# PSUM bank rotation of the down-projection steps, the waits ahead of the next batch's first query products, and setup-block semaphores

A Trainium2 kernel in raw Bass, reviewed for correctness before it was run.

## The reference

~~~python
import numpy as np
import jax
import jax.numpy as jnp
def _softmax(x, axis=-1):
    return jax.nn.softmax(x, axis=axis)
def _gelu(x):
    return jax.nn.gelu(x, approximate=True)
def _silu(x):
    return jax.nn.silu(x)
def _sigmoid(x):
    return jax.nn.sigmoid(x)
def _layernorm(x, axis=-1, eps=1e-05):
    m = jnp.mean(x, axis=axis, keepdims=True)
    v = jnp.var(x, axis=axis, keepdims=True)
    return (x - m) / jnp.sqrt(v + eps)
def _scatter_add(tgt, idx, src, axis=0):
    return tgt.at[idx].add(src)
def _segment_sum(src, seg, n):
    return jax.ops.segment_sum(src, seg, n)
kernel_name = 'mk_macaron_d1_jaxref_r8_affb2e'
def setup_inputs(seed: int=0):
    np.random.seed(seed)
    _w = jnp.asarray
    def _L0_attn_setup():
        import jax, jax.numpy as jnp
        import numpy as np
        B, S, D = (1, 256, 512)
        H = 32
        QL = 192
        KVL = 64
        DN = 128
        DR = 64
        DV = 128
        BASE = 10000.0
        FACTOR = 40.0
        BFAST, BSLOW = (32.0, 1.0)
        OLD_CTX = 4096.0
        MSCALE = 1.0
        def _yarn_inv_freq():
            freqs = 1.0 / BASE ** (jnp.arange(0, DR, 2, dtype=jnp.float32) / DR)
            wavelengths = 2.0 * jnp.pi / freqs
            ramp = jnp.clip((wavelengths / OLD_CTX - BSLOW) / (BFAST - BSLOW), 0.0, 1.0)
            scale = 1.0 - ramp + ramp * FACTOR
            return (freqs / scale, MSCALE)
        def _apply_rope(x, inv_freq, mscale):
            seq = x.shape[-2]
            pos = jnp.arange(seq, dtype=jnp.float32)
            f = jnp.concatenate([pos[:, None] * inv_freq[None, :]] * 2, axis=-1)
            cos = jnp.cos(f) * mscale
            sin = jnp.sin(f) * mscale
            half = DR // 2
            x1, x2 = (x[..., :half], x[..., half:])
            c1, c2 = (cos[:, :half], cos[:, half:])
            s2 = sin[:, half:]
            return jnp.concatenate([x1 * c1 - x2 * s2, x1 * s2 + x2 * c2], axis=-1)
        key = jax.random.key(seed)
        ks = jax.random.split(key, 10)
        def glorot(k, shape):
            lim = np.sqrt(6.0 / (shape[0] + shape[1])).astype(np.float32)
            return jax.random.uniform(k, shape, jnp.float32, -lim, lim)
        return {'hidden_states': jax.random.normal(ks[0], (B, S, D), jnp.float32), 'w_q_down': glorot(ks[1], (D, QL)), 'w_q_up_nope': glorot(ks[2], (QL, H * DN)), 'w_q_up_rope': glorot(ks[3], (QL, H * DR)), 'w_kv_down': glorot(ks[4], (D, KVL)), 'w_k_rope': glorot(ks[5], (D, DR)), 'w_uk': glorot(ks[6], (H * DN, KVL)), 'w_uv': glorot(ks[7], (H * DV, KVL)), 'w_out': glorot(ks[8], (H * DV, D))}
    _L0_attn_in = _L0_attn_setup()
    def _L0_ffn_setup():
        import jax, jax.numpy as jnp
        import numpy as np
        SCALING = 16.0 / 8.0
        GAMMA = 1.0
        EPS = 1e-12
        key = jax.random.key(seed)
        ks = jax.random.split(key, 8)
        B, T, H, O = (4, 256, 512, 512)
        E_tot, E_act, r = (16, 4, 8)
        return {'x': jax.random.normal(ks[0], (B, T, H), jnp.float32), 'W_base': jax.random.normal(ks[1], (O, H), jnp.float32) * 0.02, 'b_base': jax.random.normal(ks[2], (O,), jnp.float32) * 0.02, 'lora_A': jax.random.normal(ks[3], (E_tot, r, H), jnp.float32) * 0.02, 'lora_B': jax.random.normal(ks[4], (E_tot, O, r), jnp.float32) * 0.02, 'router_W': jax.random.normal(ks[5], (E_tot, H), jnp.float32) * 0.02, 'router_b': jax.random.normal(ks[6], (E_tot,), jnp.float32) * 0.02, 'domain_prior': jax.random.uniform(ks[7], (E_tot,), jnp.float32), 'active': jnp.arange(E_act, dtype=jnp.int32)}
    _L0_ffn_in = _L0_ffn_setup()
    _d = {'L0_attn_hidden_states': _L0_attn_in['hidden_states'], 'L0_attn_w_q_down': _L0_attn_in['w_q_down'], 'L0_attn_w_q_up_nope': _L0_attn_in['w_q_up_nope'], 'L0_attn_w_q_up_rope': _L0_attn_in['w_q_up_rope'], 'L0_attn_w_kv_down': _L0_attn_in['w_kv_down'], 'L0_attn_w_k_rope': _L0_attn_in['w_k_rope'], 'L0_attn_w_uk': _L0_attn_in['w_uk'], 'L0_attn_w_uv': _L0_attn_in['w_uv'], 'L0_attn_w_out': _L0_attn_in['w_out'], 'L0_ffn_W_base': _L0_ffn_in['W_base'], 'L0_ffn_b_base': _L0_ffn_in['b_base'], 'L0_ffn_lora_A': _L0_ffn_in['lora_A'], 'L0_ffn_lora_B': _L0_ffn_in['lora_B'], 'L0_ffn_router_W': _L0_ffn_in['router_W'], 'L0_ffn_router_b': _L0_ffn_in['router_b'], 'L0_ffn_domain_prior': _L0_ffn_in['domain_prior'], 'L0_ffn_active': _L0_ffn_in['active']}
    _x0 = _d['L0_attn_hidden_states']
    _d['L0_attn_hidden_states'] = jax.random.normal(jax.random.fold_in(jax.random.key(seed), 1), (4, 512, 512), dtype=_x0.dtype)
    del _x0
    return _d
def reference(L0_attn_hidden_states, L0_attn_w_q_down, L0_attn_w_q_up_nope, L0_attn_w_q_up_rope, L0_attn_w_kv_down, L0_attn_w_k_rope, L0_attn_w_uk, L0_attn_w_uv, L0_attn_w_out, L0_ffn_W_base, L0_ffn_b_base, L0_ffn_lora_A, L0_ffn_lora_B, L0_ffn_router_W, L0_ffn_router_b, L0_ffn_domain_prior, L0_ffn_active):
    def _L0_attn_ref(hidden_states, w_q_down, w_q_up_nope, w_q_up_rope, w_kv_down, w_k_rope, w_uk, w_uv, w_out):
        import jax, jax.numpy as jnp
        import numpy as np
        B, S, D = (1, 256, 512)
        H = 32
        QL = 192
        KVL = 64
        DN = 128
        DR = 64
        DV = 128
        BASE = 10000.0
        FACTOR = 40.0
        BFAST, BSLOW = (32.0, 1.0)
        OLD_CTX = 4096.0
        MSCALE = 1.0
        def _yarn_inv_freq():
            freqs = 1.0 / BASE ** (jnp.arange(0, DR, 2, dtype=jnp.float32) / DR)
            wavelengths = 2.0 * jnp.pi / freqs
            ramp = jnp.clip((wavelengths / OLD_CTX - BSLOW) / (BFAST - BSLOW), 0.0, 1.0)
            scale = 1.0 - ramp + ramp * FACTOR
            return (freqs / scale, MSCALE)
        def _apply_rope(x, inv_freq, mscale):
            seq = x.shape[-2]
            pos = jnp.arange(seq, dtype=jnp.float32)
            f = jnp.concatenate([pos[:, None] * inv_freq[None, :]] * 2, axis=-1)
            cos = jnp.cos(f) * mscale
            sin = jnp.sin(f) * mscale
            half = DR // 2
            x1, x2 = (x[..., :half], x[..., half:])
            c1, c2 = (cos[:, :half], cos[:, half:])
            s2 = sin[:, half:]
            return jnp.concatenate([x1 * c1 - x2 * s2, x1 * s2 + x2 * c2], axis=-1)
        b, s, _ = hidden_states.shape
        c_q = hidden_states @ w_q_down
        q_nope = (c_q @ w_q_up_nope).reshape(b, s, H, DN).transpose(0, 2, 1, 3)
        q_rope = (c_q @ w_q_up_rope).reshape(b, s, H, DR).transpose(0, 2, 1, 3)
        c_kv = hidden_states @ w_kv_down
        k_rope = (hidden_states @ w_k_rope)[:, None]
        inv_freq, mscale = _yarn_inv_freq()
        q_rope = _apply_rope(q_rope, inv_freq, mscale)
        k_rope = _apply_rope(k_rope, inv_freq, mscale)
        wuk = w_uk.reshape(H, DN, KVL)
        q_lat = jnp.einsum('bhsd,hdr->bhsr', q_nope, wuk)
        scores = jnp.einsum('bhsr,btr->bhst', q_lat, c_kv) + jnp.einsum('bhsd,btd->bhst', q_rope, k_rope[:, 0])
        scores = scores / jnp.sqrt(jnp.float32(DN + DR))
        causal = jnp.tril(jnp.ones((s, s), dtype=bool))
        scores = jnp.where(causal, scores, jnp.finfo(scores.dtype).min)
        probs = jax.nn.softmax(scores, axis=-1)
        out_lat = jnp.einsum('bhst,btr->bhsr', probs, c_kv)
        wuv = w_uv.reshape(H, DV, KVL)
        out = jnp.einsum('bhsr,hdr->bhsd', out_lat, wuv)
        out = out.transpose(0, 2, 1, 3).reshape(b, s, H * DV)
        return out @ w_out
    def _L0_ffn_ref(x, W_base, b_base, lora_A, lora_B, router_W, router_b, domain_prior, active):
        import jax, jax.numpy as jnp
        import numpy as np
        SCALING = 16.0 / 8.0
        GAMMA = 1.0
        EPS = 1e-12
        y = jnp.einsum('bth,oh->bto', x, W_base) + b_base
        A = lora_A[active]
        Bm = lora_B[active]
        z = jnp.einsum('bth,erh->bter', x, A)
        contribs = jnp.einsum('bter,eor->bteo', z, Bm) * SCALING
        logits = jnp.einsum('bth,eh->bte', x, router_W) + router_b
        logits = logits[..., active]
        prior = domain_prior[active]
        alpha = jax.nn.softmax(jnp.log(prior + EPS) + logits / GAMMA, axis=-1)
        return y + jnp.einsum('bteo,bte->bto', contribs, alpha)
    x = L0_attn_hidden_states
    x = x + 0.5 * _L0_ffn_ref(_layernorm(x, axis=-1), L0_ffn_W_base, L0_ffn_b_base, L0_ffn_lora_A, L0_ffn_lora_B, L0_ffn_router_W, L0_ffn_router_b, L0_ffn_domain_prior, L0_ffn_active)
    x = x + _L0_attn_ref(_layernorm(x, axis=-1), L0_attn_w_q_down, L0_attn_w_q_up_nope, L0_attn_w_q_up_rope, L0_attn_w_kv_down, L0_attn_w_k_rope, L0_attn_w_uk, L0_attn_w_uv, L0_attn_w_out)
    x = x + 0.5 * _L0_ffn_ref(_layernorm(x, axis=-1), L0_ffn_W_base, L0_ffn_b_base, L0_ffn_lora_A, L0_ffn_lora_B, L0_ffn_router_W, L0_ffn_router_b, L0_ffn_domain_prior, L0_ffn_active)
    return x
_drawn_inputs = setup_inputs
def setup_inputs(seed=0):
    import zlib
    import numpy as np
    out = dict(_drawn_inputs(seed))
    spreads = {}
    factors = {'L0_attn_w_q_down': 4.698,
     'L0_attn_w_q_up_nope': 8.0,
     'L0_attn_w_q_up_rope': 4.882,
     'L0_attn_w_k_rope': 4.86,
     'L0_attn_w_uk': 8.0,
     'L0_ffn_b_base': 3.144,
     'L0_ffn_router_W': 6.679,
     'L0_ffn_router_b': 184.647,
     'L0_ffn_domain_prior': 200.0}
    for name, (base, spread) in spreads.items():
        noise = np.random.default_rng([zlib.crc32(name.encode()), seed]).standard_normal(out[name].shape)
        drawn = base * np.exp(spread * noise) if base else spread * noise
        out[name] = jnp.asarray(drawn.astype(out[name].dtype))
    for name, factor in factors.items():
        out[name] = (out[name] * factor).astype(out[name].dtype)
    return out
~~~

## The kernel before

This version passed the check below.

Parts that the change does not touch are left out, as marked.

~~~python
from contextlib import ExitStack
import numpy as np
import concourse.bass as bass
from concourse import mybir
F32 = mybir.dt.float32
F32R = mybir.dt.float32r
BF16 = mybir.dt.bfloat16
I32 = mybir.dt.int32
ALU = mybir.AluOpType
ACT = mybir.ActivationFunctionType
AX = mybir.AxisListType.X
P = 128
NB, S, D = 4, 512, 512
ST = S // P
KC = D // P
H = 32
QL, KVL, DN, DR, DV = 192, 64, 128, 64, 128
HD = KVL + DR
HALF = DR // 2
NE, R = 4, 8
NZ = NE * R
EPS_LN = 1e-5
EPS_PRIOR = 1e-12
LORA_SCALE = 16.0 / 8.0
SCORE_SCALE = float(np.float32(1.0) / np.sqrt(np.float32(DN + DR)))
MASKED = -1e30
PAIRS = H // 2
STEPS = 3 * ST
FIRST, DOWN = ST, 2 * ST
OH = D // 2
W0 = OH + NZ + NE
WB = W0 + OH
DC = QL + KVL + DR
UNITS = 5
BODY_PAIRS = 4
BODY = UNITS * BODY_PAIRS
BODIES = PAIRS // BODY_PAIRS
MEMBERS = (
# ... lines 39 to 44 left out
RING = 4
T_LAG = 3
PV_SLOT = {1: 0, 3: 1, 4: 2}
PV_GROUP = (0, 0, 1, 1, 2)
OUT_SLOT = {1: 0, 2: 1, 3: 2, 4: 3}
TAIL = UNITS + 1
ACT_BANKS = (0, 2, 4)
ACT_COPIES = (1, 1, 2, 2, 3)
DVE_COPIES = (0, 1, 1, 2, 2)
_INS = ["L0_attn_hidden_states", "L0_attn_w_q_down", "L0_attn_w_q_up_nope", "L0_attn_w_q_up_rope",
# ... lines 55 to 67 left out
def build(nc, hidden, w_q_down, w_q_up_nope, w_q_up_rope, w_kv_down, w_k_rope, w_uk, w_uv, w_out,
          W_base, b_base, lora_A, lora_B, router_W, router_b, domain_prior, active,
          rope_cos, rope_sin, out):
    with ExitStack() as ctx:
        def sem(name):
            return ctx.enter_context(nc.semaphore(name))
# ... lines 74 to 161 left out
        fold_staging = [after_scores[0]]
        wout_nat = [place(f"wout_nat{i}", [P, 4, D], F32, fold_staging) for i in range(2)]
        x_next = place("x_next", [P, ST, D], F32, after_scores)
        Y = [ctx.enter_context(nc.psum_tensor(f"Y{i}", [P, 2, 512], F32)) for i in range(2)]
        XZ = [ctx.enter_context(nc.psum_tensor(f"XZ{i}", [P, 2, 512], F32)) for i in range(2)]
        X, Z = [xz[:, 0, :] for xz in XZ], [xz[:, 1, :] for xz in XZ]
        score_ps, probT_ps = X, Z
        o_ps, out_ps, q_ps, qT_ps = Y[0][:, 0, :], Y[0][:, 1, :], Y[1][:, 0, :], Y[1][:, 1, :]
        weights_ps = (Z[0], Y[1][:, 1, :])
        nopeTa_ps, nopeTb_ps, fold_banks = (X[0], Y[0][:, 0, :]), (X[1], Y[0][:, 1, :]), (Z[1], Y[1][:, 0, :])
        last_out_ps = (Y[0][:, 1, :], Y[1][:, 0, :], Y[1][:, 1, :], Y[0][:, 0, :])
        def f32(t):
            return t.bitcast(F32)
        active_in, x_in = sem("active_in"), [sem(f"x_in{t}") for t in range(ST)]
        tables_in, ffn_in, gather_in = sem("tables_in"), sem("ffn_in"), sem("gather_in")
        down_in, rope_in, uk_in = sem("down_in"), sem("rope_in"), sem("uk_in")
        nope_in = [sem(f"nope_in{i}") for i in range(2)]
        out_in = [sem(f"out_in{i}") for i in range(2)]
        ident_set, masks_set, up_zeroed = sem("ident_set"), sem("masks_set"), sem("up_zeroed")
        up_filled = sem("up_filled")
        baseT_ps, base_hi, base_lo = sem("baseT_ps"), sem("base_hi"), sem("base_lo")
        loraT_ps, lora_hi_set, lora_lo_set = sem("loraT_ps"), sem("lora_hi_set"), sem("lora_lo_set")
        upT_ps, up_hi, up_lo = sem("upT_ps"), sem("up_hi"), sem("up_lo")
        prior_eps, prior_ln, prior_done = sem("prior_eps"), sem("prior_ln"), sem("prior_done")
        down_hi_set, rope_hi_set, side_lo_set = sem("down_hi_set"), sem("rope_hi_set"), sem("side_lo_set")
        nopeT_ps, nopeTa_set, nopeTb_set = sem("nopeT_ps"), sem("nopeTa_set"), sem("nopeTb_set")
        fold_ps, fold_hi, fold_lo = sem("fold_ps"), sem("fold_hi"), sem("fold_lo")
        outw_ps, outw_hi, outw_lo = sem("outw_ps"), sem("outw_hi"), sem("outw_lo")
        stats_set = sem("stats_set")
        G4 = H // 4
        GATHERED = 5 * NE + 1
        def loop(eng, start, end):
            return nc.Fori(start, end, engines=(eng.engine,), hint_back_edge=True)
        def rounds(eng, n, body):
            body(0)
            with loop(eng, 1, n) as i:
                body(i)
        def pipelined(eng, opening, body, between):
            opening()
            body(0)
            between()
            with loop(eng, 1, G4 // 2 - 1) as i:
                body(i)
            body(G4 // 2 - 1)
        def final(g):
            return isinstance(g, int) and g == G4 - 1
        def first(i):
            return isinstance(i, int) and i == 0
        with nc.Block() as block:
            @block.sync
            def _(sp):
# ... lines 213 to 216 left out
                for e in range(NE):
# ... lines 218 to 221 left out
                    sp.dma_start(up_b[:, :, e, :],
                                 lora_B[bass.ds(a, 1), :, :].rearrange("e (c p) r -> p (e c) r", p=P)
                                 ).then_inc(gather_in, 16)
                    sp.dma_start(router_row[:, e:e + 1],
                                 router_b[bass.ds(a, 1)].unsqueeze(0).broadcast_to([P, 1])).then_inc(gather_in, 16)
                    sp.dma_start(prior_raw[:, e:e + 1],
                                 domain_prior[bass.ds(a, 1)].unsqueeze(0).broadcast_to([P, 1])).then_inc(gather_in, 16)
                for t in range(ST):
                    sp.dma_start(x_sb[:, t, :], hidden[0, t * P:(t + 1) * P, :]).then_inc(x_in[t], 16)
            @block.gpsimd
            def _(pool):
                pool.memset(ident[:], 0.0).then_inc(ident_set, 1)
                pool.memset(causal[:], 0.0).then_inc(ident_set, 1)
                pool.memset(ones, 1.0)
                pool.memset(eps, EPS_LN)
                pool.memset(minus_half, -0.5)
                pool.memset(three_halves, 1.5)
                pool.memset(up_nat[:], 0.0).then_inc(up_zeroed, 1)
                pool.wait_ge(ident_set, 2)
                pool.affine_select(out=ident[:], in_=ident[:], compare_op=ALU.not_equal, fill=1.0, base=0,
                                   pattern=[[-1, P]], channel_multiplier=1).then_inc(ident_set, 1)
                pool.affine_select(out=causal[:], in_=causal[:], compare_op=ALU.is_ge, fill=MASKED, base=0,
                                   pattern=[[-1, P]], channel_multiplier=1).then_inc(masks_set, 1)
                pool.wait_ge(ident_set, 3)
                pool.tensor_copy(ident_bf[:], ident[:]).then_inc(masks_set, 1)
                pool.wait_ge(rope_hi_set, 1)
                nc.gpsimd.tensor_tensor(wq1_lo[:, :, KVL:HD], rope_a[:], f32(wq1_hi[:, :, KVL:HD]),
                                        ALU.subtract).then_inc(side_lo_set, 1)
                pool.wait_ge(down_hi_set, 1)
                nc.gpsimd.tensor_tensor(wd_lo[:], down_nat[:], f32(wd_hi[:]), ALU.subtract)
            @block.scalar
            def _(act):
                act.dma_start(wbase_nat[:], W_base.rearrange("(c p) h -> p c h", p=P)).then_inc(ffn_in, 16)
                act.dma_start(uk_sb[:], w_uk.rearrange("(h d) r -> d h r", d=DN)).then_inc(uk_in, 16)
                for half in range(2):
                    if half:
                        act.dma_start(rope_a[:], w_q_up_rope[0:P, :].rearrange("q (h d) -> q h d", d=DR)).then_inc(rope_in, 16)
                        for j in range(2):
                            act.dma_start(rope_bb[64 * j:64 * j + 64, :, :],
                                          w_q_up_rope[P:QL, :].rearrange("q (h d) -> q h d", d=DR)).then_inc(rope_in, 16)
                    heads, cols = slice(16 * half, 16 * half + 16), slice(16 * half * DN, 16 * (half + 1) * DN)
                    act.dma_start(nope_a[:, heads, :], w_q_up_nope[0:P, cols]
                                  .rearrange("q (h d) -> q h d", d=DN)).then_inc(nope_in[half], 16)
                    act.dma_start(nope_b[:, heads, :], w_q_up_nope[P:QL, cols]
                                  .rearrange("q (h d) -> q h d", d=DN)).then_inc(nope_in[half], 16)
                for c in range(KC):
# ... lines 268 to 277 left out
                def rotary_hi():
                    act.wait_ge(rope_in, 48)
                    nc.scalar.activation(wq2[:, :, KVL:HD], rope_bb[:], ACT.Copy)
                    nc.scalar.activation(wq1_hi[:, :, KVL:HD], rope_a[:], ACT.Copy).then_inc(rope_hi_set, 1)
                def nopeTa_copy(g, j):
                    act.wait_ge(nopeT_ps, g + 1)
# ... lines 284 to 296 left out
                pipelined(act, lambda: nopeTa_copy(0, 0), query_hi, rotary_hi)
                act.wait_ge(prior_eps, 1)
                nc.scalar.activation(prior_row, prior_raw[:], ACT.Ln).then_inc(prior_ln, 1)
                act.wait_ge(down_in, 48)
                nc.scalar.activation(wd_hi[:], down_nat[:], ACT.Copy).then_inc(down_hi_set, 1)
                act.wait_ge(loraT_ps, 1)
                nc.scalar.activation(wb_hi[:, :, OH:W0], weights_ps[1][:, 0:KC * (NZ + NE)].rearrange("p (c n) -> p c n", c=KC),
                                     ACT.Copy).then_inc(lora_hi_set, 1)
                act.wait_ge(upT_ps, 1)
                nc.scalar.activation(lora_up[:], weights_ps[0], ACT.Copy).then_inc(up_hi, 1)
            @block.tensor
            def _(pe):
                pe.wait_ge(ident_set, 3)
                pe.wait_ge(ffn_in, 16)
                for c in range(KC):
# ... lines 312 to 356 left out
                for c in range(KC):
                    last = nc.tensor.transpose(weights_ps[1][:, c * (NZ + NE):(c + 1) * (NZ + NE)],
                                               lora_nat[:, c * P:(c + 1) * P], ident[0:NZ + NE, 0:NZ + NE])
                last.then_inc(loraT_ps, 1)
                pe.wait_ge(up_filled, 1)
                for o in range(KC):
                    last = nc.tensor.transpose(weights_ps[0][:, o * P:(o + 1) * P], up_nat[:, o, :], ident[:])
                last.then_inc(upT_ps, 1)
            @block.vector
            def _(dve):
                nc.vector.memset(f32(cq_lo[64:P, 1, :]), 0.0)
                for c in range(KC):
# ... lines 369 to 371 left out
                    nc.vector.tensor_tensor(wb_lo[:, c, W0:WB], weights_ps[c % 2][:, OH:D], f32(wb_hi[:, c, W0:WB]),
                                            ALU.subtract).then_inc(base_lo, 1)
                def rotary_lo():
                    dve.wait_ge(rope_hi_set, 1)
                    nc.vector.tensor_tensor(wq2[64:P, :, KVL:HD], rope_bb[64:P, :, :], f32(wq2[64:P, :, KVL:HD]), ALU.subtract)
                def nopeTb_copy(g, j):
                    dve.wait_ge(nopeT_ps, g + 1)
                    nc.vector.tensor_copy(nopeT_b[j][:], nopeTb_ps[j][:, 0:256].rearrange("p (h q) -> p h q", h=4)
                                          ).then_inc(nopeTb_set, 1)
                def query_lo(i):
                    for j in range(2):
# ... lines 383 to 387 left out
                        nc.vector.tensor_tensor(wq1_lo[:, heads, 0:KVL],
                                                fold_banks[j][:, 0:256].rearrange("p (h r) -> p h r", h=4),
                                                f32(wq1_hi[:, heads, 0:KVL]), ALU.subtract)
                        nc.vector.tensor_tensor(wq2[64:P, heads, 0:KVL],
                                                fold_banks[j][64:P, 256:512].rearrange("p (h r) -> p h r", h=4),
                                                f32(wq2[64:P, heads, 0:KVL]), ALU.subtract).then_inc(fold_lo, 1)
                pipelined(dve, lambda: nopeTb_copy(0, 0), query_lo, rotary_lo)
                dve.wait_ge(tables_in, 32)
                dve.wait_ge(gather_in, 16 * GATHERED)
                dve.wait_ge(up_zeroed, 1)
                for j in range(2):
                    nc.vector.tensor_copy(up_nat[:, :, 64 * j:64 * j + NZ], up_b[:].rearrange("p c e r -> p c (e r)"))
                    last = nc.vector.tensor_copy(up_nat[:, :, 64 * j + NZ:64 * j + NZ + 1], bias_nat[:].unsqueeze(2))
                last.then_inc(up_filled, 1)
                nc.vector.tensor_scalar(prior_raw[:], prior_raw[:], EPS_PRIOR, None, ALU.add).then_inc(prior_eps, 1)
                for t in range(ST):
                    dve.wait_ge(x_in[t], 16)
                    nc.vector.bn_stats(stats[:, t, :], x_sb[:, t, :]).then_inc(stats_set, 1)
                dve.wait_ge(lora_hi_set, 1)
                nc.vector.tensor_tensor(wb_lo[:, :, OH:W0], weights_ps[1][:, 0:KC * (NZ + NE)]
                                        .rearrange("p (c n) -> p c n", c=KC), f32(wb_hi[:, :, OH:W0]),
                                        ALU.subtract).then_inc(lora_lo_set, 1)
                dve.wait_ge(up_hi, 1)
                nc.vector.tensor_tensor(lora_up[64:P, :], weights_ps[0][64:P, :], f32(lora_up[64:P, :]),
                                        ALU.subtract).then_inc(up_lo, 1)
                dve.wait_ge(prior_ln, 1)
                nc.vector.tensor_tensor(prior_row, prior_row, router_row[:], ALU.add).then_inc(prior_done, 1)
        xn_set = sem("xn_set")
        var_set, eps_added, rough_set = sem("var_set"), sem("eps_added"), sem("rough_set")
        newton_set, rstd_set = sem("newton_set"), sem("rstd_set")
        down_newton_set, down_rstd_set = sem("down_newton_set"), sem("down_rstd_set")
        xT_ps, xT_hi_set, xT_lo_set = sem("xT_ps"), sem("xT_hi_set"), sem("xT_lo_set")
        z_ps, logit_set, max_set, logit_exp_set = sem("z_ps"), sem("logit_set"), sem("max_set"), sem("logit_exp_set")
        sum_inv_set, alpha_set, za_set = sem("sum_inv_set"), sem("alpha_set"), sem("za_set")
        zT_ps, zT_hi_set, zT_lo_set = sem("zT_ps"), sem("zT_hi_set"), sem("zT_lo_set")
        y_done, x_updated, z_static = sem("y_done"), sem("x_updated"), sem("z_static")
        x_out = [sem(f"x_out{t}") for t in range(ST)]
        down_ps, down_set, k_cos_set, k_rot_set = sem("down_ps"), sem("down_set"), sem("k_cos_set"), sem("k_rot_set")
        ckT_ps, ckT_hi, ckT_lo = sem("ckT_ps"), sem("ckT_hi"), sem("ckT_lo")
        scores_ps, neg_max_set, prob_set = sem("scores_ps"), sem("neg_max_set"), sem("prob_set")
        inv_sum_set, prob_scaled, probT_done = sem("inv_sum_set"), sem("prob_scaled"), sem("probT_done")
        probT_by_act, probT_by_dve = sem("probT_by_act"), sem("probT_by_dve")
        pv_done = sem("pv_done")
        oT_hi_set, oT_lo_set = sem("oT_hi_set"), sem("oT_lo_set")
        q_done, q_lat_set, q_rot_set, q_tok_set = sem("q_done"), sem("q_lat_set"), sem("q_rot_set"), sem("q_tok_set")
        qT_done, qT_hi_set, qT_lo_set = sem("qT_done"), sem("qT_hi_set"), sem("qT_lo_set")
        y_ps, y_added = sem("y_ps"), sem("y_added")
        GROUPS_0, GROUPS = 1 + ST, 3 + ST
        def banks_of(s, opening=False):
            if opening:
                return (Y[1], XZ[1])[s % 2]
            if s >= DOWN:
                return (Y[0], XZ[1], Y[1], Y[0])[s - DOWN]
            return (XZ[1], Y[1], Y[0])[s % 3]
        def attention(b, slot_work, tail):
            for u in range(BODY):
                slot_work(0, u)
            with loop(b[1], 1, BODIES - 1) as g:
                for u in range(BODY):
                    slot_work(g, u)
            for u in range(BODY + tail):
                slot_work(BODIES - 1, u)
        def known(g, u, least):
            return not isinstance(g, int) or BODY * g + u >= least
        def within(g, u, most):
            return not isinstance(g, int) or BODY * g + u <= most
        def output_index(g, p):
            return (BODY_PAIRS // 2) * g + (p - 3) // 2
        def copy_probT(eng, do, b, g, v):
            pair = 16 * b + BODY_PAIRS * g + v // UNITS
            eng.wait_ge(probT_done, 80 * b + BODY * g + v + 1)
# ... lines 459 to 465 left out
        SLOTS = UNITS * PAIRS
        LAST_PAIR = PAIRS - 1
        with nc.Block() as block:
            @block.sync
            def _(sp):
                def sequence(b, last):
# ... lines 472 to 476 left out
                    for t in range(ST):
                        sp.wait_ge(x_updated, 8 * b + 4 + t + 1)
                        sp.dma_start(out[bass.ds(b, 1), t * P:(t + 1) * P, :].rearrange("a p d -> (a p) d"),
                                     x_sb[:, t, :]).then_inc(x_out[t], 16)
# ... lines 481 to 496 left out
            @block.gpsimd
            def _(pool):
                def z_constants():
                    for i in range(2):
# ... lines 501 to 505 left out
                def rough_deviations(group, s, n):
                    pool.wait_ge(var_set, group + 1)
                    nc.gpsimd.tensor_tensor(var_eps[:, s:s + n], moments[:, s:s + n, 1],
                                            eps.broadcast_to([P, n]), ALU.add).then_inc(eps_added, 1)
                    pool.wait_ge(eps_added, group + 1)
                    nc.gpsimd.tensor_tensor(rough[:, s:s + n], var_eps[:, s:s + n],
                                            minus_half.broadcast_to([P, n]), ALU.pow).then_inc(rough_set, 1)
                def down_deviations(b, s):
                    d, at = 4 * (b + 1) + s - DOWN, slice(s, s + 1)
                    group = GROUPS_0 + GROUPS * (b + 1) - ST + s - DOWN
                    rough_deviations(group, s, 1)
                    pool.wait_ge(rough_set, group + 1)
                    nc.gpsimd.tensor_tensor(newton[:, at], rough[:, at], rough[:, at], ALU.mult).then_inc(down_newton_set, 1)
                    pool.wait_ge(down_newton_set, 4 * d + 1)
                    nc.gpsimd.tensor_tensor(newton[:, at], newton[:, at], var_eps[:, at], ALU.mult).then_inc(down_newton_set, 1)
                    pool.wait_ge(down_newton_set, 4 * d + 2)
                    nc.gpsimd.tensor_tensor(newton[:, at], newton[:, at], minus_half, ALU.mult).then_inc(down_newton_set, 1)
                    pool.wait_ge(down_newton_set, 4 * d + 3)
                    nc.gpsimd.tensor_tensor(newton[:, at], newton[:, at], three_halves, ALU.add).then_inc(down_newton_set, 1)
                    pool.wait_ge(down_newton_set, 4 * d + 4)
                    nc.gpsimd.tensor_tensor(rstd[:, at], newton[:, at], rough[:, at], ALU.mult).then_inc(down_rstd_set, 1)
                def halves(b, n, half):
                    m = 32 * b + 2 * n + half
                    pool.wait_ge(q_rot_set, m + 1)
                    rot = q_tok[:, :, :, KVL:HD].rearrange("p t h (k f) -> p (t h) k f", k=2)
                    nc.gpsimd.tensor_tensor(rot, rot, q_sin[:, :, ::-1, :], ALU.add).then_inc(q_tok_set, 1)
                def steps(b, start, end):
                    group = GROUPS_0 + GROUPS * b
                    if end > FIRST:
                        rough_deviations(group if start == 0 else 0, FIRST, ST)
                    if start == 0:
                        rough_deviations(group + (1 if end > FIRST else 0), 0, 2)
                        pool.wait_ge(y_ps, 32 * b + 29)
                    z_constants()
                    if start == 0:
# ... lines 541 to 546 left out
                def attend(b):
                    def work(g, u):
                        if u % UNITS in (0, 2) and within(g, u, UNITS * LAST_PAIR - 1):
                            halves(b, BODY_PAIRS * g + u // UNITS + 1, (u % UNITS) // 2)
                        if within(g, u, SLOTS - 1):
                            n = 80 * b + BODY * g + u
                            pool.wait_ge(inv_sum_set, n + 1)
                            for m, (_, i, c) in enumerate(MEMBERS[u % UNITS]):
                                w = (i + 1) * P
# ... lines 556 to 558 left out
                            last.then_inc(prob_scaled, 1)
                    attention((b, pool), work, 0)
                steps(-1, FIRST, STEPS)
                with loop(pool, 0, NB - 1) as b:
                    attend(b)
                    steps(b, 0, STEPS)
                attend(NB - 1)
                steps(NB - 1, 0, FIRST)
            @block.tensor
            def _(pe):
                def transpose_x(b, s):
                    pe.wait_ge(xn_set, 12 * b + 8 + s + 1)
                    for c in range(KC):
                        last = nc.tensor.transpose(X[0][:, c * P:(c + 1) * P],
                                                   xn[s % 2][:, c * P:(c + 1) * P], ident[:])
                    last.then_inc(xT_ps, 1)
                def wait_for_products(b, s, start):
                    m, updated, down = 12 * b + 8 + s, 8 * b + 4, 4 * (b + 1)
                    if start == FIRST:
                        if start + 2 <= s < DOWN + 2:
                            pe.wait_ge(x_updated, updated + s - 1)
                        elif s >= DOWN + 2:
                            pe.wait_ge(ckT_hi, down + s - DOWN - 1)
                            pe.wait_ge(ckT_lo, down + s - DOWN - 1)
                    elif start == 0 and s in (1, 2):
                        pe.wait_ge(y_added, 32 * b + 30 + s)
                    elif start + 3 <= s < DOWN + 3:
                        pe.wait_ge(x_updated, updated + min(s - 2, DOWN))
                    elif s == DOWN + 3:
                        pe.wait_ge(ckT_hi, down + 1)
                        pe.wait_ge(ckT_lo, down + 1)
                    pe.wait_ge(xT_hi_set, m + 1)
                    pe.wait_ge(xT_lo_set, m + 1)
                def ffn_products(b, s, half):
                    a, z = ((0, W0), (W0, WB))[half]
                    for c in range(KC):
                        for j, (xt, w) in enumerate(((xT_hi, wb_hi), (xT_hi, wb_lo), (xT_lo, wb_hi))):
                            last = nc.tensor.matmul(banks_of(s, first(b + 1))[:, half, 0:z - a], xt[s % 2][:, c, :], w[:, c, a:z],
                                                    start=(c == 0 and j == 0), stop=(c == KC - 1 and j == 2))
                    if half == 0:
                        last.then_inc(z_ps, 1)
                def down_products(b, s, half):
                    for c in (2 * half, 2 * half + 1):
                        for j, (xt, w) in enumerate(((xT_hi, wd_hi), (xT_hi, wd_lo), (xT_lo, wd_hi))):
                            last = nc.tensor.matmul(banks_of(s, first(b + 1))[:, 0, 0:DC], xt[s % 2][:, c, :], w[:, c, :],
                                                    start=(c == 0 and j == 0), stop=(c == KC - 1 and j == 2))
                    if half:
                        last.then_inc(down_ps, 1)
                def transpose_z(b, s):
                    pe.wait_ge(za_set, 8 * b + 4 + s + 1)
                    nc.tensor.transpose(Z[0][:, 0:P], za[s % 2][:].rearrange("p a z -> p (a z)"),
                                        ident[:]).then_inc(zT_ps, 1)
                def lora(b, s):
                    f = 8 * b + 4 + s
# ... lines 613 to 620 left out
                def transpose_down(b, s):
# ... lines 622 to 624 left out
                    for a in range(3):
                        last = nc.tensor.transpose(banks_of(s, first(b + 1))[:, 1, a * P:(a + 1) * P], down[s % 2][:, a, :], ident[:])
                    last.then_inc(ckT_ps, 1)
                def fold_output(g):
# ... lines 629 to 637 left out
                def steps(b, start, end):
                    transpose_x(b, start)
                    for s in range(start, end):
                        products = ffn_products if s < DOWN else down_products
                        wait_for_products(b, s, start)
                        products(b, s, 0)
                        if s > start:
                            (transpose_z if s <= DOWN else transpose_down)(b, s - 1)
                        if s + 1 < end:
                            transpose_x(b, s + 1)
                        if start == FIRST:
                            fold_output(s - FIRST)
                        products(b, s, 1)
                        if start < s <= DOWN:
                            lora(b, s - 1)
                    if end == FIRST:
                        transpose_z(b, end - 1)
                        lora(b, end - 1)
                    else:
                        pe.wait_ge(ckT_hi, 4 * (b + 1) + ST - 1)
                        pe.wait_ge(ckT_lo, 4 * (b + 1) + ST - 1)
                        q_products(b + 1, 0, 0, True)
                        transpose_down(b, end - 1)
                        q_transposes(b + 1, 0, 0, True)
                        pe.wait_ge(ckT_hi, 4 * (b + 2))
                        pe.wait_ge(ckT_lo, 4 * (b + 2))
                        q_products(b + 1, 0, 1, False)
                        q_transposes(b + 1, 0, 1, False)
                def q_products(b, n, half, opening):
                    m = 32 * b + 2 * n + half
                    if not opening:
                        pe.wait_ge(q_lat_set, m)
                        pe.wait_ge(q_rot_set, m)
                    cols = [w[:, bass.ds(2 * n, 2), :].rearrange("p h r -> p (h r)") for w in (wq1_hi, wq1_lo, wq2)]
                    for tt in range(2):
                        rows = slice((2 * half + tt) * P, (2 * half + tt + 1) * P)
                        parts = ((cq_hi[:, 0, rows], cols[0]), (cq_hi[:, 0, rows], cols[1]), (cq_lo[:, 0, rows], cols[0]),
                                 (cq_hi[:, 1, rows], cols[2]), (cq_lo[:, 1, rows], cols[2]))
                        for j, (c, w) in enumerate(parts):
                            last = nc.tensor.matmul(q_ps[:, tt * 256:(tt + 1) * 256], c, w, start=(j == 0), stop=(j == 4))
                    last.then_inc(q_done, 1)
                def q_transposes(b, n, half, opening):
# ... lines 680 to 685 left out
                    for h in range(2):
                        for tt in range(2):
                            last = nc.tensor.transpose(qT_ps[:, (2 * h + tt) * P:(2 * h + tt + 1) * P],
                                                       q_tok[:, tt, h, :], ident[:])
                    last.then_inc(qT_done, 1)
                def scores(b, g, u):
# ... lines 692 to 810 left out
            def _(act):
# ... lines 812 to 829 left out
                def ckT_high(b, s):
# ... lines 831 to 834 left out
                    nc.scalar.activation(kT_hi[:, rows], bank[:, 2 * P:3 * P], ACT.Copy,
                                         scale=SCORE_SCALE).then_inc(ckT_hi, 1)
                def output_hi(g):
                    act.wait_ge(outw_ps, g + 1)
# ... lines 839 to 910 left out
            def _(dve):
# ... lines 912 to 921 left out
                def deviations(group, s, n, roughs):
# ... lines 923 to 927 left out
                    dve.wait_ge(newton_set, 3 * group + 2)
                    nc.vector.tensor_scalar(newton[:, at], newton[:, at], -0.5, 1.5, ALU.mult, ALU.add).then_inc(newton_set, 1)
                    dve.wait_ge(newton_set, 3 * group + 3)
                    nc.vector.tensor_tensor(rstd[:, at], newton[:, at], rough[:, at], ALU.mult).then_inc(rstd_set, 1)
                    dve.wait_ge(rstd_set, group + 1)
                def norm(b, s, start):
                    if s >= start + 2:
                        dve.wait_ge(xT_ps, 12 * b + 8 + s - 1)
                    nc.vector.tensor_scalar(xn[s % 2][:], source(b, s)[:, s % ST, :], moments[:, s, 0:1],
                                            rstd[:, s:s + 1], ALU.subtract, ALU.mult).then_inc(xn_set, 1)
                def xT_low(b, s, stats_count=None):
                    dve.wait_ge(xT_hi_set, 12 * b + 8 + s + 1)
                    if stats_count is not None:
                        dve.wait_ge(stats_set, stats_count)
                    nc.vector.tensor_tensor(xT_lo[s % 2][:].rearrange("p c q -> p (c q)"), X[0],
                                            f32(xT_hi[s % 2][:]).rearrange("p c q -> p (c q)"),
                                            ALU.subtract).then_inc(xT_lo_set, 1)
                def gate_logits(b, s):
                    f = 8 * b + 4 + s
                    dve.wait_ge(z_ps, f + 1)
                    nc.vector.tensor_tensor(logit, banks_of(s, first(b + 1))[:, 0, OH + NZ:W0], prior_row, ALU.add).then_inc(logit_set, 1)
                    dve.wait_ge(logit_set, f + 1)
                    nc.vector.reduce_max(neg_logit_max, logit, AX, negate=True).then_inc(max_set, 1)
# ... lines 951 to 968 left out
                def z_low(b, s):
                    dve.wait_ge(zT_hi_set, 8 * b + 4 + s + 1)
                    nc.vector.tensor_tensor(zT_lo[s % 2][0:64, :], Z[0][0:64, 0:P], f32(zT_hi[s % 2][0:64, :]),
                                            ALU.subtract).then_inc(zT_lo_set, 1)
                def update_rows(b, s):
                    if FIRST <= s and not first(b + 1):
# ... lines 975 to 977 left out
                    nc.vector.scalar_tensor_tensor(out=new, in0=banks_of(s, first(b + 1))[:, :, 0:OH], scalar=0.5, in1=old,
                                                   op0=ALU.mult, op1=ALU.add).then_inc(x_updated, 1)
                def key_rotary(b, s):
                    t, d = s - DOWN, 4 * (b + 1) + s - DOWN
# ... lines 982 to 988 left out
                    dve.wait_ge(k_cos_set, d + 1)
                    nc.vector.tensor_tensor(rot, rot, k_sin[:, ::-1, :], ALU.add).then_inc(k_rot_set, 1)
                def ckT_low(b, s):
                    bank = banks_of(s, first(b + 1))[:, 1, :]
                    rows = slice((s - DOWN) * P, (s - DOWN + 1) * P)
                    dve.wait_ge(ckT_hi, 4 * (b + 1) + s - DOWN + 1)
                    nc.vector.tensor_tensor(cq_lo[:, 0, rows], bank[:, 0:P], f32(cq_hi[:, 0, rows]), ALU.subtract)
                    nc.vector.tensor_tensor(cq_lo[0:64, 1, rows], bank[0:64, P:2 * P], f32(cq_hi[0:64, 1, rows]),
                                            ALU.subtract)
                    nc.vector.scalar_tensor_tensor(out=kT_lo[:, rows], in0=bank[:, 2 * P:3 * P], scalar=SCORE_SCALE,
                                                   in1=f32(kT_hi[:, rows]), op0=ALU.mult,
                                                   op1=ALU.subtract).then_inc(ckT_lo, 1)
                def output_lo(g):
                    dve.wait_ge(outw_hi, g + 1)
                    nc.vector.tensor_tensor(wo_lo[:, 2 * g:2 * g + 2, :], Y[0][:], f32(wo_hi[:, 2 * g:2 * g + 2, :]),
                                            ALU.subtract).then_inc(outw_lo, 1)
                def steps(b, start, end):
                    group, roughs = 1 + 3 * b, GROUPS_0 + GROUPS * b
# ... lines 1007 to 1027 left out
                    for s in range(start, end):
# ... lines 1029 to 1034 left out
                        if DOWN <= s + 2 < end:
                            dve.wait_ge(x_updated, 8 * b + 4 + s - 1)
                            row_stats(b, s + 2)
                        if DOWN <= s + 2 < end:
# ... lines 1039 to 1081 left out
                def qT_low(b, n, half, par):
                    dve.wait_ge(qT_hi_set, 32 * b + 2 * n + half + 1)
                    at = slice(half * 256, (half + 1) * 256)
                    nc.vector.tensor_tensor(qT_lo[par][:, :, at], qT_ps.rearrange("p (h q) -> p h q", h=2),
                                            f32(qT_hi[par][:, :, at]), ALU.subtract).then_inc(qT_lo_set, 1)
                def inverse_sums(b, g, v):
                    n = 80 * b + BODY * g + v
# ... lines 1089 to 1091 left out
                def add_output(b, two, t, bank=out_ps):
                    dve.wait_ge(y_ps, 32 * b + 4 * two + t + 1)
                    nc.vector.tensor_tensor(x_sb[:, t, :], bank, x_sb[:, t, :], ALU.add).then_inc(y_added, 1)
                def last_outputs(b, more):
                    count = 12 * b + 8 + (ST if more else 0)
# ... lines 1097 to 1115 left out
                def attend(b, more):
                    def work(g, u):
# ... lines 1118 to 1133 left out
                        if k == 0 and known(g, u, 2 * UNITS):
                            dve.wait_ge(oT_hi_set, 16 * b + BODY_PAIRS * g + p - 1)
                            nc.vector.tensor_tensor(oT_lo[p % 2][:], o_ps, f32(oT_hi[p % 2][:]),
                                                    ALU.subtract).then_inc(oT_lo_set, 1)
                        if last_slot and more:
                            row_moments(DOWN - 1).then_inc(var_set, 1)
# ... lines 1140 to 1155 left out
def kernel(**inputs):
# ... lines 1157 to 1162 left out
    for name in _INS:
        a = _np.ascontiguousarray(inputs[name])
        arrays[f"in_{name}_dram"] = a
        args.append(nc.dram_tensor(f"in_{name}_dram", a.shape, _mybir.dt.from_np(a.dtype), kind="ExternalInput").ap())
    for name, a in zip(("rope_cos", "rope_sin"), rope_tables()):
        arrays[f"in_{name}_dram"] = a
        args.append(nc.dram_tensor(f"in_{name}_dram", a.shape, F32, kind="ExternalInput").ap())
    args.append(nc.dram_tensor("out_0_dram", (NB, S, D), F32, kind="ExternalOutput").ap())
# ... lines 1171 to 1174 left out
~~~

## The change

The down-projection steps that close each batch's step loop now alternate between two PSUM pairs, `Y[0]` and `XZ[1]`, so they no longer use `Y[1]`. That leaves `Y[1]` free once the last feed-forward step has been added to the rows. The tensor engine can then start the next batch's first query products without waiting for the third down-projection transpose to be evacuated. Setup semaphores that nothing waits on are dropped, leaving the barrier between the two blocks to order those writes.

~~~diff
--- before.py
+++ after.py
@@ -176,15 +176,15 @@
         tables_in, ffn_in, gather_in = sem("tables_in"), sem("ffn_in"), sem("gather_in")
         down_in, rope_in, uk_in = sem("down_in"), sem("rope_in"), sem("uk_in")
         nope_in = [sem(f"nope_in{i}") for i in range(2)]
         out_in = [sem(f"out_in{i}") for i in range(2)]
-        ident_set, masks_set, up_zeroed = sem("ident_set"), sem("masks_set"), sem("up_zeroed")
+        ident_set, up_zeroed = sem("ident_set"), sem("up_zeroed")
         up_filled = sem("up_filled")
         baseT_ps, base_hi, base_lo = sem("baseT_ps"), sem("base_hi"), sem("base_lo")
-        loraT_ps, lora_hi_set, lora_lo_set = sem("loraT_ps"), sem("lora_hi_set"), sem("lora_lo_set")
-        upT_ps, up_hi, up_lo = sem("upT_ps"), sem("up_hi"), sem("up_lo")
-        prior_eps, prior_ln, prior_done = sem("prior_eps"), sem("prior_ln"), sem("prior_done")
-        down_hi_set, rope_hi_set, side_lo_set = sem("down_hi_set"), sem("rope_hi_set"), sem("side_lo_set")
+        loraT_ps, lora_hi_set = sem("loraT_ps"), sem("lora_hi_set")
+        upT_ps, up_hi = sem("upT_ps"), sem("up_hi")
+        prior_eps, prior_ln = sem("prior_eps"), sem("prior_ln")
+        down_hi_set, rope_hi_set = sem("down_hi_set"), sem("rope_hi_set")
         nopeT_ps, nopeTa_set, nopeTb_set = sem("nopeT_ps"), sem("nopeTa_set"), sem("nopeTb_set")
         fold_ps, fold_hi, fold_lo = sem("fold_ps"), sem("fold_hi"), sem("fold_lo")
         outw_ps, outw_hi, outw_lo = sem("outw_ps"), sem("outw_hi"), sem("outw_lo")
         stats_set = sem("stats_set")
@@ -240,14 +240,14 @@
                 pool.wait_ge(ident_set, 2)
                 pool.affine_select(out=ident[:], in_=ident[:], compare_op=ALU.not_equal, fill=1.0, base=0,
                                    pattern=[[-1, P]], channel_multiplier=1).then_inc(ident_set, 1)
                 pool.affine_select(out=causal[:], in_=causal[:], compare_op=ALU.is_ge, fill=MASKED, base=0,
-                                   pattern=[[-1, P]], channel_multiplier=1).then_inc(masks_set, 1)
+                                   pattern=[[-1, P]], channel_multiplier=1)
                 pool.wait_ge(ident_set, 3)
-                pool.tensor_copy(ident_bf[:], ident[:]).then_inc(masks_set, 1)
+                pool.tensor_copy(ident_bf[:], ident[:])
                 pool.wait_ge(rope_hi_set, 1)
                 nc.gpsimd.tensor_tensor(wq1_lo[:, :, KVL:HD], rope_a[:], f32(wq1_hi[:, :, KVL:HD]),
-                                        ALU.subtract).then_inc(side_lo_set, 1)
+                                        ALU.subtract)
                 pool.wait_ge(down_hi_set, 1)
                 nc.gpsimd.tensor_tensor(wd_lo[:], down_nat[:], f32(wd_hi[:]), ALU.subtract)
             @block.scalar
             def _(act):
@@ -405,14 +405,14 @@
                     nc.vector.bn_stats(stats[:, t, :], x_sb[:, t, :]).then_inc(stats_set, 1)
                 dve.wait_ge(lora_hi_set, 1)
                 nc.vector.tensor_tensor(wb_lo[:, :, OH:W0], weights_ps[1][:, 0:KC * (NZ + NE)]
                                         .rearrange("p (c n) -> p c n", c=KC), f32(wb_hi[:, :, OH:W0]),
-                                        ALU.subtract).then_inc(lora_lo_set, 1)
+                                        ALU.subtract)
                 dve.wait_ge(up_hi, 1)
                 nc.vector.tensor_tensor(lora_up[64:P, :], weights_ps[0][64:P, :], f32(lora_up[64:P, :]),
-                                        ALU.subtract).then_inc(up_lo, 1)
+                                        ALU.subtract)
                 dve.wait_ge(prior_ln, 1)
-                nc.vector.tensor_tensor(prior_row, prior_row, router_row[:], ALU.add).then_inc(prior_done, 1)
+                nc.vector.tensor_tensor(prior_row, prior_row, router_row[:], ALU.add)
         xn_set = sem("xn_set")
         var_set, eps_added, rough_set = sem("var_set"), sem("eps_added"), sem("rough_set")
         newton_set, rstd_set = sem("newton_set"), sem("rstd_set")
         down_newton_set, down_rstd_set = sem("down_newton_set"), sem("down_rstd_set")
@@ -436,9 +436,9 @@
         def banks_of(s, opening=False):
             if opening:
                 return (Y[1], XZ[1])[s % 2]
             if s >= DOWN:
-                return (Y[0], XZ[1], Y[1], Y[0])[s - DOWN]
+                return (Y[0], XZ[1])[s % 2]
             return (XZ[1], Y[1], Y[0])[s % 3]
         def attention(b, slot_work, tail):
             for u in range(BODY):
                 slot_work(0, u)
@@ -581,13 +581,13 @@
                             pe.wait_ge(ckT_hi, down + s - DOWN - 1)
                             pe.wait_ge(ckT_lo, down + s - DOWN - 1)
                     elif start == 0 and s in (1, 2):
                         pe.wait_ge(y_added, 32 * b + 30 + s)
-                    elif start + 3 <= s < DOWN + 3:
-                        pe.wait_ge(x_updated, updated + min(s - 2, DOWN))
-                    elif s == DOWN + 3:
-                        pe.wait_ge(ckT_hi, down + 1)
-                        pe.wait_ge(ckT_lo, down + 1)
+                    elif start + 3 <= s < DOWN + 2:
+                        pe.wait_ge(x_updated, updated + s - 2)
+                    elif s >= DOWN + 2:
+                        pe.wait_ge(ckT_hi, down + s - DOWN - 1)
+                        pe.wait_ge(ckT_lo, down + s - DOWN - 1)
                     pe.wait_ge(xT_hi_set, m + 1)
                     pe.wait_ge(xT_lo_set, m + 1)
                 def ffn_products(b, s, half):
                     a, z = ((0, W0), (W0, WB))[half]
@@ -653,10 +653,12 @@
                     if end == FIRST:
                         transpose_z(b, end - 1)
                         lora(b, end - 1)
                     else:
-                        pe.wait_ge(ckT_hi, 4 * (b + 1) + ST - 1)
-                        pe.wait_ge(ckT_lo, 4 * (b + 1) + ST - 1)
+                        pe.wait_ge(x_updated, 8 * b + 4 + DOWN)
+                        if start == FIRST:
+                            pe.wait_ge(ckT_hi, ST - 1)
+                            pe.wait_ge(ckT_lo, ST - 1)
                         q_products(b + 1, 0, 0, True)
                         transpose_down(b, end - 1)
                         q_transposes(b + 1, 0, 0, True)
                         pe.wait_ge(ckT_hi, 4 * (b + 2))
~~~

## The check

The check is the build for the chip, then a run in the instruction-level simulator with its race detector on. The run must end, and the outputs must be finite and agree with the reference within bounds. The ways it can end:

A. it passes
B. a data race: two accesses to the same memory (SBUF, PSUM or DRAM) that nothing orders, a PSUM bank conflict among them
C. a semaphore race: a wait that different increments can meet, or an increment or clear that is not ordered with a wait and can change what the wait sees
D. deadlock or hang: instructions wait on each other for ever, whether the build finds the cycle, the simulator stops, or the run times out
E. NaN or inf turns up in an output or on the way
F. wrong values: finite, but they differ from the reference by more than the check allows
G. a read of memory that was never written or still holds another tile's data, or an access out of bounds
H. the build refuses the kernel: no space, an operand or instruction that the hardware rules do not allow, or a check of the builder such as low-precision accumulation
I. the chip stops the program with an error

## The review, before the run

**Bank map, start == 0.** Steps 0 to 7 keep `(XZ[1], Y[1], Y[0])[s % 3]`, so 5 is in `Y[0]`, 6 in `XZ[1]` and 7 in `Y[1]`. With `DOWN` = 8, steps 8 to 11 now use `Y[0]`, `XZ[1]`, `Y[0]`, `XZ[1]`. The visible consumers (`gate_logits`, `update_rows`, `ckT_low`, `transpose_down`) take the bank from `banks_of(s, first(b + 1))`, so writers and readers move together.

**Reuse of each pair:**
- Step 8 over step 5 waits `x_updated >= updated + 6`. The update of step k brings the count to `updated + k + 1`, so step 5 is finished.
- Step 9 over step 6 waits `updated + 7`. Safe, and unchanged.
- Step 10 over step 8 in `Y[0]` waits `ckT_hi` and `ckT_lo >= down + 1`, the evacuation of step 8. The old step 11 reused `Y[0]` from step 8 under this same wait.
- Step 11 over step 9 in `XZ[1]` waits `down + 2`. The opening already did this on the same pair.
- Reads of half 0 by the down copy precede `transpose_down`, hence the ckT counts.

**Query products.** `q_ps` and `qT_ps` are the two banks of `Y[1]`, last used by step 7. `pe.wait_ge(x_updated, 8 * b + 4 + DOWN)` asks for 8b+12, exactly the count after step 7. `update_rows` reads both halves, so both banks are free. Gate and z reads come earlier, behind `za_set` and `transpose_z`.

Half 0 reads `cq_hi` and `cq_lo` rows 0 to 255, written by steps 8 and 9. The tensor engine has already waited for `down + 2` at step 11, so those rows are ready. `ckT_high` and `ckT_low` of step 10 may still be writing rows 256 to 383, which are disjoint. Half 1 still waits for `4 * (b + 2)`.

**Opening, b = -1.** Its banks are `(Y[1], XZ[1])[s % 2]`, so step 10 is in `Y[1]`. The retained `ckT >= ST - 1` = 3 covers it. The `x_updated` target is -8+4+8 = 4, and steps 4 to 7 give four increments.

**Entry to attention.** Step 11 now ends in `XZ[1]`, which holds `X[1]` and `Z[1]` for scores and transposed probabilities. The tensor engine waits for all four ckT evacuations before half 1, and its own order puts scores later. The opening already ended there.

**Deadlock.** At step 10 the engine needs ckT of step 8, transposed in iteration 9. At step 11 it needs step 9, transposed in iteration 10. The opening runs the same tensor loop with these very waits. The remaining risk is a start-dependent order in the omitted ScalarE and VectorE step code, for instance step 8's evacuation placed behind work that needs step 10's products. Nothing visible does that; `row_stats(b, s + 2)` needs only `x_updated` through step 7.

**Semaphores.** `x_updated` and both ckT counters are incremented by one engine each and only grow, so no wait can be met by a stranger's increment. The removed `masks_set`, `lora_lo_set`, `up_lo`, `prior_done` and `side_lo_set` have no visible wait. A wait left in omitted code would fail at build as an undefined name.

Their data (`causal`, `ident_bf`, `wq1_lo`, `wb_lo`, `lora_up`, `prior_row`) is consumed in the second block, as far as the shown code tells. The earlier version already left the final `wd_lo` write on GpSimd without an increment and passed, so the end of the block orders such writes. `ident_set` and the intermediate `*_hi` semaphores survive.

**Numerics, shapes, memory.** Operands, accumulation flags and tile sizes are unchanged. `DC` = 320 columns fits one bank, and every bank is written before it is read.

**Least trust.** The tighter waits at steps 10 and 11, because the evacuation order on ScalarE and VectorE for start == 0 is partly out of view.

A 83, B 5, C 1, D 5, E 0, F 2, G 1, H 3, I 0.
Forecast: A.

## The result

The version passed the check.

## Which parts matter

Each of these was run through the same check:

- the change without its part at lines 180 to 186 (from `ident_set, masks_set, up_zeroed = sem("ident_set"), sem("masks_set"), `) of the kernel before: passed the check
- the change without its part at lines 585 to 589 (from `elif start + 3 <= s < DOWN + 3:`) of the kernel before: passed the check
- the change without its part at lines 657 to 658 (from `pe.wait_ge(ckT_hi, 4 * (b + 1) + ST - 1)`) of the kernel before: passed the check

## Why

**Step 10 in `Y[0]`.** For start == 0, steps 2, 5, 8 and 10 use `Y[0]`. `pe.wait_ge(ckT_hi, down + s - DOWN - 1)` and its `ckT_lo` twin ask for `down + 1` at step 10. That is the evacuation of step 8, the pair's previous user. Step 8 itself waits for `x_updated` at `updated + 6`, the count after step 5.

**Step 11 in `XZ[1]`.** The same lines ask for `down + 2`, the evacuation of step 9. Step 9 follows step 6 behind `updated + 7`.

**What the second run shows.** With the old waits restored under the new banks, step 10 asks only for `updated + 8`, the count after step 7. Step 11 asks only for `down + 1`. The first query products then read rows 128 to 255 of `cq_hi` and `cq_lo` with no printed ckT wait that covers step 9. That version passed.

As the race detector was on, some other path very likely orders those evacuations. The likely one is the pair of waits on `xT_hi_set` and `xT_lo_set`. The tensor engine issues `transpose_down` of step s - 2 before `transpose_x` of step s. If ScalarE and VectorE evacuate in that same order, the xT waits already imply the ckT counts. The step bodies of those engines are left out above, so this path is an inference. The new ckT waits state the order directly, but the check does not need them.

**Query products in `Y[1]`.** `q_ps` and `qT_ps` are the two banks of `Y[1]`, last used, for start == 0, by step 7. The new `pe.wait_ge(x_updated, 8 * b + 4 + DOWN)` asks for 8b + 12, the count after step 7. `update_rows` reads `[:, :, 0:OH]`, so both banks are covered.

This count is in fact already implied. At s = 9 the vector engine runs `dve.wait_ge(x_updated, 8 * b + 4 + s - 1)`, which is 8b + 12, before `row_stats` for step 11. The statistics feed the `xn` that step 11 transposes, and the tensor engine waits for step 11's xT before these products. The run that keeps the older, stricter ckT wait passed too.

Half 0 reads rows 0 to 255 while step 10 may still write rows 256 to 383, so the columns are disjoint. Half 1 waits for `4 * (b + 2)`.

**The opening.** `banks_of` with `opening` true still puts step 10 in `Y[1]`. There `pe.wait_ge(ckT_hi, ST - 1)` keeps `q_transposes` from overwriting `Y[1][:, 1, :]` before step 10's transposes are evacuated.

**Slips that could have mattered (not run).** Dropping the `if start == FIRST` waits would remove that explicit order. Keeping the old `banks_of` with the new end-of-steps waits would do the same for start == 0, with step 10 back in `Y[1]`. Whether the omitted waits in `q_transposes` would cover either case is not settled.

**Setup semaphores.** The removed names have no printed wait, and the build passed. The run with the declarations kept tests only unused semaphores. It does not test the removed increments by themselves. The version as a whole shows that what orders these writes without the increments, by the account of the change the barrier between the two blocks, is enough in the simulator. The earlier version already left the `wd_lo` write without an increment.

## On a chip

A simulator pass does not settle whether the end of the first `nc.Block()` waits for engine completion of the now unsignalled writes, such as `prior_row` and `ident_bf`. The Trainium skill's "PSUM — Partial Sum Buffer" page warns that an increment on a sequencer-only instruction can fire while earlier engine work is still in flight, whereas a drain waits for the engine to go idle. How this block ends is not shown.

## The review in hindsight

The forecast was right. The deciding step was the bank map worked out step by step, together with "8b+12, exactly the count after step 7. `update_rows` reads both halves, so both banks are free." Splitting off the opening, where step 10 stays in `Y[1]`, closed the other risky place.

One thing was missed, without harm. The review placed its least trust in "The tighter waits at steps 10 and 11" and rested the readiness of rows 0 to 255 on the wait for `down + 2`. That argument holds, but the run with the old waits passed, so those waits are not what the check hangs on. What the review did not notice is that the new `x_updated` wait is already implied by `dve.wait_ge(x_updated, 8 * b + 4 + s - 1)` ahead of `row_stats` for step 11. That line was printed, and it shows that this wait adds no new hang.

## What to carry to other kernels

When a bank rotation changes, list the previous user of each bank at every step and match the wait to that user's last reader, separately for each entry to the loop that picks different banks. When a wait is dropped, also check the SBUF rows that the next instruction reads, since the old wait may have covered those as well as the bank. A wait that can be left out with the check still passing suggests that another path gives the order in the simulator, so look for that chain in the code before calling the wait essential and before dropping it.
